# A change to a kernel

A Trainium2 kernel in raw Bass. Each change is traced through the code before it is run; then its result is given, and at the end why.

## The inputs

From the reference program:

~~~python
kernel_name = 'mk_gnn_ffn_d2_gnn_r32_7d6529'
~~~

The reference program's inputs, by name, type and shape:

~~~text
x: float32 [512, 512]
src: int32 [16384]
dst: int32 [16384]
edge_attr_16: float32 [16384, 16]
edge_weight: float32 [16384]
L0_gnn_Wq: float32 [512, 512]
L0_gnn_bq: float32 [512]
L0_gnn_Wk: float32 [512, 512]
L0_gnn_bk: float32 [512]
L0_gnn_Wv: float32 [512, 512]
L0_gnn_bv: float32 [512]
L0_gnn_Wo: float32 [512, 512]
L0_gnn_bo: float32 [512]
L0_gnn_We: float32 [16, 8]
L0_gnn_be: float32 [8]
L0_ffn_router_w: float32 [512, 8]
L0_ffn_router_b: float32 [8]
L0_ffn_gate_up_proj: float32 [8, 512, 2048]
L0_ffn_gate_up_proj_bias: float32 [8, 2048]
L0_ffn_down_proj: float32 [8, 1024, 512]
L0_ffn_down_proj_bias: float32 [8, 512]
L1_gnn_ln_gamma: float32 [512]
L1_gnn_ln_beta: float32 [512]
L1_gnn_cheb_W: float32 [5, 512, 512]
L1_gnn_cheb_b: float32 [512]
L1_gnn_lin_W: float32 [512, 512]
L1_gnn_lin_b: float32 [512]
L1_ffn_Wr: float32 [8, 512]
L1_ffn_br: float32 [8]
L1_ffn_W1: float32 [8, 512, 1024]
L1_ffn_b1: float32 [8, 1024]
L1_ffn_W2: float32 [8, 1024, 512]
L1_ffn_b2: float32 [8, 512]
~~~

## The kernel

This version passes the check below. Parts that the changes do not touch are left out, as marked.

~~~python
from contextlib import ExitStack
import concourse.bass as bass
from concourse import mybir
from concourse.alu_op_type import AluOpType as ALU
ACT = mybir.ActivationFunctionType
F32 = mybir.dt.float32
F16 = mybir.dt.float16
I32 = mybir.dt.int32
U32 = mybir.dt.uint32
AX_X = mybir.AxisListType.X
P = 128
X_SCALE = 16.0
W_SCALE = 256.0
XW_BACK = 1.0 / (X_SCALE * W_SCALE)
# ... lines 15 to 17 left out
B_SCALE = 64.0
LN_EPS = 1e-5
SHARE = 4096.0
class Chain:
    def __init__(self, eng, sem):
        self.eng, self.sem, self.base, self.k = eng, sem, 0, 0
    def add(self, ins):
        self.k += 1
        ins.then_inc(self.sem, 1)
    def link(self, ins):
        self.k += 1
        ins.then_inc(self.sem, 1)
        self.eng.wait_ge(self.sem, self.base + self.k)
def build_network(nc, a, out):
    N, D = a["x"].shape
# ... lines 33 to 39 stand in the diff
    GP = P // GN
    NE = a["router_b"].shape[0]
    J = a["chunks0"].shape[1]
    W = 64
    S = 160
    TAIL = S - P
    MORE = 2 * N // (S + 1)
    PASSES = NE + MORE
# ... lines 48 to 50 left out
    with ctx:
        def sb(name, shape, dt):
            return ctx.enter_context(nc.sbuf_tensor(name, shape, dt))
        def sem(name):
            return ctx.enter_context(nc.semaphore(name))
        KB = 256
        r_stage = sb("r_stage", [P, 24 * KB], F32)
        r_split = sb("r_split", [P, 48 * KB], F32)
        r_gnn = sb("r_gnn", [P, 48 * KB], F32)
        r_work = sb("r_work", [P, 28 * KB], F32)
        r_mid = sb("r_mid", [P, 16 * KB], F32)
        x_sb = sb("x_sb", [P, T, D], F32)
# ... lines 63 to 65 left out
        def view(region, start_kb, n, dt, pattern=None, **sizes):
            per = 2 if dt == F16 else 1
            ap = region[:, int(start_kb * KB):int(start_kb * KB) + n // per]
            if dt != F32:
                ap = ap.bitcast(dt)
            return ap.rearrange(pattern, **sizes) if pattern else ap
        xT_hi = view(r_xT, 0, K * N, F16, "p (k n) -> p k n", k=K)
        xT_lo = view(r_xT, 4, K * N, F16, "p (k n) -> p k n", k=K)
# ... lines 74 to 85 stand in the diff
        qkvo_hi = [view(r_gnn, 8 * m, K * D, F16, "p (k n) -> p k n", k=K) for m in range(4)]
        qkvo_lo = [view(r_gnn, 8 * m + 4, K * D, F16, "p (k n) -> p k n", k=K) for m in range(4)]
        v_sb = view(r_mid, 0, T * D, F32, "p (t d) -> p t d", t=T)
        score = view(r_mid, 8, T * P, F32, "p (t k h) -> p t k h", t=T, k=GN)
        iota_i = view(r_mid, 10, N, F32).bitcast(I32)
        eb_f = view(r_mid, 12, C * H, F32, "p (c h) -> p c h", h=H)
        dl_hot = view(r_gnn, 32, C * GN, F16, "p (c g) -> p c g", g=GN)
        eb_hi = view(r_gnn, 36, C * H, F16, "p (c h) -> p c h", h=H)
# ... lines 94 to 100 stand in the diff
        w_f = view(r_gnn, 47, C, F32)
        src_r = view(r_mid, 8, P, F32)
        dst_r = view(r_mid, 8.5, P, F32)
        rel_r = view(r_mid, 9, P, F32)
        GC = 4
# ... lines 106 to 141 left out
        bk_lo = view(r_work, 4, T * D, F16, "p (t d) -> p t d", t=T)
        xT_f = [view(r_work, 2 * k, N, F32) for k in range(K)]
        out_t = [view(r_work, 16 + 2 * t, D, F32) for t in range(T)]
        iota_n = sb("iota_n", [P, N], F16)
# ... lines 146 to 151 stand in the diff
        base_i = view(r_lap, 3, C, F32)[0:1, :].bitcast(I32)
        flag_f = sb("flag_f", [1, 2], F32)
        flag_i = sb("flag_i", [1, 1], I32)
        src_f = view(r_lap, 0, C, F32)
        dst_f = view(r_lap, 0.5, C, F32)
# ... lines 157 to 172 left out
        cols = sb("cols", [P, 4, K], F32)
        rows = [view(r_mid, 0.5 * i, P, F32) for i in range(2)]
        cb_bc = sb("cb_bc", [P, D], F32)
        lb_bc = sb("lb_bc", [P, D], F32)
        rt_raw = [sb(f"rt_raw{f}", [P, K, NE], F32) for f in range(2)]
        rt_hi = [sb(f"rt_hi{f}", [P, K, NE], F16) for f in range(2)]
        rt_lo = [sb(f"rt_lo{f}", [P, K, NE], F16) for f in range(2)]
        rt_b = [sb(f"rt_b{f}", [P, NE], F32) for f in range(2)]
        cols_of = [2 * J + K, J + K]
        bias = [sb(f"bias{f}", [P, PASSES, cols_of[f]], F32) for f in range(2)]
        bias_sel = [view(r_work, 24, MORE * cols_of[f] * NE, F32, "p (i c e) -> p i c e", i=MORE, c=cols_of[f])
                    for f in range(2)]
        b_out = [view(r_mid, 1 + 2 * f, D, F32)[0:NE, :] for f in range(2)]
# ... lines 186 to 196 left out
        before_me = sb("before_me", [P, P], F16)
# ... lines 198 to 201 left out
        slot_id = sb("slot_id", [P, 2], F32)
# ... lines 203 to 222 left out
        list_f = sb("list_f", [1, 24], F32)
        list_i = [sb(f"list_i{f}", [1, 24], I32) for f in range(2)]
        x_dram = [nc.dram_tensor(f"x_dram{f}", [N + 1 + S, D], F32, kind="Internal").ap() for f in range(2)]
        pb = [ctx.enter_context(nc.psum_tensor(f"pb{i}", [P, 512], F32)) for i in range(8)]
        rows_psum = sem("rows_psum")
        rows_read = sem("rows_read")
        x_in = sem("x_in")
        edges_in = sem("edges_in")
        edge_rows = sem("edge_rows")
        edge_cols = sem("edge_cols")
        base_ready = sem("base_ready")
        attr_in = sem("attr_in")
        wraw_in = [sem(f"wraw_in{m}") for m in range(4)]
        small_in = sem("small_in")
        tables = sem("tables")
        iota_step = sem("iota_step")
        dch = sem("dve_chain")
        ach = sem("act_chain")
# ... lines 241 to 249 stand in the diff
        xlo_ready = sem("xlo_ready")
        qw_hi = sem("qw_hi")
        qw_lo = sem("qw_lo")
        qk_psum = sem("qk_psum")
        qk_ready = sem("qk_ready")
        v_psum = sem("v_psum")
        v_ready = sem("v_ready")
        score_psum = sem("score_psum")
        score_read = sem("score_read")
# ... lines 259 to 279 left out
        lapf_ready = sem("lapf_ready")
        laphi_ready = sem("laphi_ready")
        laplo_ready = sem("laplo_ready")
        rt_split = sem("rt_split")
        rt_split_lo = sem("rt_split_lo")
        rt_psum = sem("rt_psum")
        rt_logit = sem("rt_logit")
        rt_exp = sem("rt_exp")
# ... lines 288 to 293 stand in the diff
        xnhi_ready = sem("xnhi_ready")
# ... lines 295 to 299 left out
        cheb_lo = sem("cheb_lo")
# ... lines 301 to 354 left out
        ex = [Expert(f) for f in range(2)]
        AHEAD = 4
        LAG = 3
        block = ctx.enter_context(nc.Block())
        def bc(ap, pos, n):
            shape = list(ap.shape)
            u = ap.unsqueeze(pos)
            shape.insert(pos, n)
            return u.to_broadcast(shape)
# ... lines 364 to 386 left out
        def _(sp):
            sp.dma_start(x_sb[:, :, :], a["x"].rearrange("(t p) d -> p t d", p=P)).then_inc(x_in, 16)
            for dst, name in ((src_i, "src"), (dst_i, "dst"), (w_f, "edge_weight")):
                sp.dma_start(dst, a[name].rearrange("(c p) -> c p", p=P)).then_inc(edges_in, 16)
            for m, name in enumerate(("Wq", "Wk", "Wv", "Wo")):
                sp.dma_start(w_raw[m].rearrange("p (k n) -> p k n", k=K),
# ... lines 393 to 400 stand in the diff
                    sp.wait_ge(x.whi, e * J + (c - 3))
                    sp.wait_ge(x.wlo, e * J + (c - 3))
                s = chunks[x.f].rearrange("e j p n -> p e j n")[:, bass.ds(w, 1), c:c + 1, :]
                sp.dma_start(x.stage(c), s.rearrange("p e j n -> p (e j n)")).then_inc(x.w_in[c % 4], 16)
            def load_matrix(m):
                sp.dma_start(cheb_raw[m], a["cheb_lin"][m].rearrange("(k p) n -> p k n", p=P)).then_inc(cheb_in[m], 16)
            def keep_x(f):
                rows = x_dram[f][1:N + 1, :].rearrange("(t p) d -> p t d", p=P)
                for t in range(T):
                    sp.dma_start(rows[:, t, :], x_sb[:, t, :]).then_inc(x_kept[f], 16)
                for s, n in enumerate((P, TAIL)):
                    o = N + 1 + s * P
                    sp.dma_start(x_dram[f][o:o + n, :], x_sb[0:n, 0, :]).then_inc(x_kept[f], 16)
# ... lines 414 to 463 left out
        def _(pool):
# ... lines 465 to 471 left out
            nc.gpsimd.affine_select(out=mask[:, :], in_=mask[:, :], compare_op=ALU.is_ge, fill=0.0,
                                    base=0, pattern=[[-GN, GP]], channel_multiplier=1).then_inc(iota_step, 1)
            pool.wait_ge(iota_step, 4)
            nc.gpsimd.affine_select(out=mask[:, :], in_=mask[:, :], compare_op=ALU.is_ge, fill=0.0,
                                    base=GN - 1, pattern=[[GN, GP]], channel_multiplier=-1).then_inc(tables, 1)
            nc.gpsimd.tensor_copy(iota_n[:, :], iota_i).then_inc(tables, 1)
# ... lines 478 to 483 left out
            nc.gpsimd.tensor_copy(slot_id[:, :], slot_i[:, :]).then_inc(tables, 1)
            def inv_sqrt(n):
                pool.wait_ge(var_ready, n + 1)
# ... lines 487 to 500 stand in the diff
            nc.gpsimd.iota(node_i[:, :], pattern=[[P, T]], base=1, channel_multiplier=1).then_inc(rank_step, 1)
# ... lines 502 to 551 left out
        def _(act):
# ... lines 553 to 561 left out
            for f, name in enumerate(("router_w", "WrT")):
                act.dma_start(rt_raw[f][:, :, :], a[name].rearrange("(k p) e -> p k e", p=P)).then_inc(small_in, 16)
            for f, name in enumerate(("down_bias", "b2")):
                act.dma_start(b_out[f], a[name]).then_inc(small_in, 16)
            def x_hi(n):
                for k in range(K):
                    act.wait_ge(xt_psum, K * n + k + 1)
                    nc.scalar.activation(xT_hi[:, k, :], pb[4 + k][:, :], ACT.Copy, scale=X_SCALE)\
                        .then_inc(xhi_ready, 1)
            def node_hi(f):
                act.wait_ge(xn_ready, T * (2 if f == 0 else 4))
                for t in range(T):
                    nc.scalar.activation(xn_hi[:, t, :], xn[:, t, :], ACT.Copy, scale=X_SCALE)\
                        .then_inc(xnhi_ready, 1)
            def weight_hi(x, e, c):
                act.wait_ge(x.w_in[c % 4], e * 32 + (c // 4 + 1) * 16)
# ... lines 578 to 598 stand in the diff
            def sources(i, b, free):
# ... lines 600 to 603 left out
                for c in range(AC):
                    one = bass.ds(i * (2 * GC) + (b * GC + c), 1)
                    nc.scalar.activation(src_off[:, c, :], iota_n[:, :], ACT.Abs, bias=src_neg[:, one])\
                        .then_inc(off_ready, 1)
                for c in range(AC):
                    act.wait_ge(off_ready, i * (2 * AC) + (b * AC + c + 1))
# ... lines 610 to 616 stand in the diff
                for b in range(2):
                    sources(i, b, True)
            act.wait_ge(scatter_psum, 1)
            act.wait_ge(score_psum, T)
# ... lines 621 to 624 left out
            nc.scalar.activation(score, score, ACT.Exp).then_inc(exp_ready, 1)
# ... lines 626 to 649 left out
            def act_hi(x, s, j, early):
# ... lines 651 to 653 left out
                nc.scalar.activation(ah_b[j % 4], ac_b[j % 2], ACT.Copy,
                                     scale=X_SCALE * XW_BACK if x.f == 0 else X_SCALE).then_inc(x.ahi, 1)
            def expert_step(x, e, j, par, first=False):
# ... lines 657 to 662 stand in the diff
                        act.wait_ge(x.act, s - 1)
                    nc.scalar.activation(gl_b[b], x.hid_bank(0, b), ACT.Gelu_apprx_sigmoid,
                                         bias=at_expert(bias[0], e, j), scale=XW_BACK).then_inc(x.gate, 1)
                else:
                    if not (first and j < 2):
                        act.wait_ge(x.alo, s - 1)
                    nc.scalar.activation(ac_b[b], x.hid_bank(0, b), ACT.Gelu, bias=at_expert(bias[1], e, j),
# ... lines 670 to 680 stand in the diff
                    weigh(x, e - 1)
            def turn_in(x, p):
                act.wait_ge(x.down, (p + 1) * J)
                for d in range(2):
                    nc.scalar.activation(yT[:, d, :], out_bank(d), ACT.Identity,
                                         bias=at_expert(bias[x.f], p, x.out_col + d), scale=XW_BACK / SHARE)\
# ... lines 687 to 693 left out
            def gathered_hi(x, e, par):
                for i in range(2):
                    act.wait_ge(x.xg_psum, e * 4 + (i + 1))
                    nc.scalar.activation(xg_hi[par][:, 2 * i:2 * i + 2, :],
                                         pb[4 + i][:, :].rearrange("p (k n) -> p k n", k=2)[:, :, 0:S],
                                         ACT.Copy).then_inc(x.xghi, 1)
            def experts(f):
# ... lines 701 to 711 left out
                    expert_step(x, NE - 1, j, 1)
# ... lines 713 to 718 stand in the diff
                turn_in(x, last)
                weigh(x, last)
                return last
            def cheb_part_hi(n):
                m = CHEB_ORDER[n]
                act.wait_ge(cheb_in[m], 16)
                if m in (2, 1):
                    act.wait_ge(cheb_lo, K * (4 - m))
                elif m == 0:
                    act.wait_ge(laplo_ready, T)
                elif m == K + 1:
                    act.wait_ge(cheb_lo, K * 4)
# ... lines 731 to 763 left out
        def _(dve):
# ... lines 765 to 785 left out
            def x_lo(n):
                for k in range(K):
                    dve.wait_ge(xhi_ready, K * n + k + 1)
                    V.scalar_tensor_tensor(xT_lo[:, k, :], pb[4 + k][:, :], X_SCALE, xT_hi[:, k, :], ALU.mult,
                                           ALU.subtract).then_inc(xlo_ready, 1)
            def node_lo(f):
                for t in range(T):
                    dve.wait_ge(xnhi_ready, T * f + t + 1)
                    V.scalar_tensor_tensor(xn_lo[:, t, :], xn[:, t, :], X_SCALE, xn_hi[:, t, :], ALU.mult,
                                           ALU.subtract).then_inc(xnlo_ready, 1)
            def weight_lo(x, e, c):
# ... lines 797 to 807 stand in the diff
            ch.link(V.tensor_reduce(span[:, 0:1], dst_r, AX_X, ALU.min))
# ... lines 809 to 824 stand in the diff
            V.tensor_copy(base_i[:, :], pb[1][0:1, 0:C])
# ... lines 826 to 831 stand in the diff
            V.tensor_copy(w_l16[:, :], w_lo[:, :])
# ... lines 833 to 894 stand in the diff
                at = bass.ds(i * (2 * GC) + b * GC, GC)
                if windowed:
                    V.tensor_tensor(rel_hot[b], bc(iota_n[:, 0:W], 1, GC), bc(rel_h[:, at], 2, W), ALU.is_equal)\
# ... lines 898 to 921 left out
            dve.wait_ge(score_psum, T)
# ... lines 923 to 926 left out
            with dve.Else():
# ... lines 928 to 934 stand in the diff
                        flat[:, 2 * i:2 * i + 2, :],
                        pb[4 + i][:, :].rearrange("p (t s q) -> p t s q", t=2, s=2)[:, :, s, :],
                        1.0 / EB_SCALE, flat[:, 2 * i:2 * i + 2, :], ALU.mult, ALU.add)
                    ch.link(ins)
            by_head = score.rearrange("p t k h -> p t h k")
            ch.link(V.tensor_reduce(hmax[:, :, :], by_head, AX_X, ALU.max))
            V.tensor_tensor(score, score, bc(hmax[:, :, :], 2, GN), ALU.subtract).then_inc(logits_ready, 1)
# ... lines 942 to 945 left out
            def spread(t):
                if t >= 2:
                    dve.wait_ge(probT_psum, t - 1)
                V.tensor_tensor(prob[t % 2], bc(score[:, t, :, :].rearrange("p k h -> p h k"), 2, GP),
                                bc(bc(mask[:, :], 1, H), 3, GN), ALU.mult).then_inc(prob_ready, 1)
# ... lines 951 to 955 left out
            def project(t):
                dve.wait_ge(proj_psum, t + 1)
                ins = V.scalar_tensor_tensor(x_sb[:, t, :], pb[2 + t % 2][:, :], XW_BACK, x_sb[:, t, :], ALU.mult,
                                             ALU.add)
                ins.then_inc(x1_ready, 1)
# ... lines 961 to 965 left out
            for t in range(T + 2):
                if t < T:
# ... lines 968 to 975 stand in the diff
            ch.link(V.tensor_tensor(dinv[:, :], dinv[:, :], has[:, :], ALU.mult))
            V.tensor_scalar(ndinv[:, :], dinv[:, :], -2.0 * LAP_SCALE, None, ALU.mult)
            for t in range(T):
                V.tensor_scalar(diag[:, t, :], ident[:, :], dinv[:, t:t + 1], None, ALU.mult).then_inc(diag_ready, 1)
# ... lines 980 to 1019 left out
            def find_more(f):
                counts = pb[2][:, 3 * T * NE:(3 * T + 1) * NE]
                for m in range(3):
                    ins = V.tensor_scalar(over[:, m, :], counts, float(S * (m + 1)), None, ALU.is_gt)
                    (ch.add if m < 2 else ch.link)(ins)
            def list_codes(f):
# ... lines 1026 to 1029 left out
                for m in range(3):
                    ins = V.tensor_scalar(step8[:, :, m], code[:, :], NE * (m + 1) - 0.5, None, ALU.is_gt)
                    (ch.add if m < 2 else ch.link)(ins)
                ch.link(V.tensor_reduce(depth[:, :], step8[:, :, :], AX_X, ALU.add))
            def list_experts(f):
                ch.add(V.tensor_scalar(base8[:, :], depth[:, :], float(S), float(S), ALU.mult, ALU.add))
                ch.add(V.tensor_scalar(list_f[:, 0:8], first8[0:1, :], 1.0, None, ALU.min))
                ch.link(V.scalar_tensor_tensor(xe[:, :], depth[:, :], -float(NE), code[:, :], ALU.mult, ALU.add))
                ch.add(V.tensor_reduce(list_f[:, 16:17], list_f[:, 0:8], AX_X, ALU.add))
# ... lines 1039 to 1045 stand in the diff
                ch.link(V.tensor_reduce(placep[:, :, NE:PASSES], xsel[:, :, :, :], AX_X, ALU.add))
                ch.link(V.tensor_tensor(placep[:, :, NE:PASSES], placep[:, :, NE:PASSES], bc(base8[:, 0:MORE], 1, T),
                                        ALU.subtract))
            def list_shares(f):
                ch.link(V.tensor_tensor(xsel[:, :, :, :], bc(comb[:, :, :], 2, MORE), bc(is_xe[:, :, :], 1, T),
                                        ALU.mult))
                ch.link(V.tensor_reduce(combp[:, :, NE:PASSES], xsel[:, :, :, :], AX_X, ALU.add))
                split_shares(NE, PASSES)
# ... lines 1054 to 1061 stand in the diff
                for t in range(T):
                    ins = V.tensor_scalar(to_slot[:, t, :], iota_n[:, 0:S], at_pass(placep, t, e), None,
                                          ALU.is_equal)
                ins.then_inc(x.slot_ready, 1)
# ... lines 1066 to 1098 left out
            def laplacian(t):
                dve.wait_ge(dinv_psum, T)
                V.scalar_tensor_tensor(lap_f[t], adj[:, t, :], ndinv[:, t:t + 1], pb[3][:, :], ALU.mult, ALU.mult)\
                    .then_inc(lapf_ready, 1)
# ... lines 1103 to 1107 left out
            def act_lo(x, s, j):
                dve.wait_ge(x.ahi, s + 1)
                V.scalar_tensor_tensor(al_b[j % 4], ac_b[j % 2], X_SCALE * XW_BACK if x.f == 0 else X_SCALE,
                                       ah_b[j % 4], ALU.mult, ALU.subtract).then_inc(x.alo, 1)
            def expert_step(x, e, j, par, first=False):
# ... lines 1113 to 1118 stand in the diff
                    dve.wait_ge(x.gate, s + 1)
                    V.scalar_tensor_tensor(ac_b[b], x.hid_bank(1, b), at_expert(bias[0], e, J + j), gl_b[b], ALU.add,
# ... lines 1121 to 1127 stand in the diff
                if j == 5:
                    to_slots(x, e + 2)
# ... lines 1130 to 1132 left out
            def experts(f):
# ... lines 1134 to 1139 left out
                for j in range(J):
                    if f == 0 and j < 2:
# ... lines 1142 to 1149 stand in the diff
                        expert_step(x, i * 2 + 1, j, 1)
                    for j in range(J):
# ... lines 1152 to 1157 stand in the diff
                further(dve, n, body)
                last = n + (NE - 1)
# ... lines 1160 to 1167 left out
            def cheb_part_lo(n):
                m = CHEB_ORDER[n]
                for k in range(K):
                    dve.wait_ge(cheb_hi, n * K + k + 1)
                    V.scalar_tensor_tensor(cheb_at(m, k, 1), cheb_raw[m][:, k, :], W_SCALE, cheb_at(m, k, 0), ALU.mult,
                                           ALU.subtract).then_inc(cheb_lo, 1)
# ... lines 1174 to 1234 left out
        def _(pe):
            MM = nc.tensor.matmul
# ... lines 1237 to 1247 left out
            def x_split(n):
                pe.wait_ge(xhi_ready, K * (n + 1))
# ... lines 1250 to 1275 stand in the diff
                    for k in range(K):
                        at = slice(c * P, (c + 1) * P)
# ... lines 1278 to 1283 stand in the diff
                pe.wait_ge(qk_ready, K + t + 1)
                at = slice(t * P, (t + 1) * P)
                for k in range(K):
                    last = mm3(pb[t][:, :], xT_hi[:, k, at], xT_lo[:, k, at], qkvo_hi[2][:, k, :],
# ... lines 1288 to 1301 stand in the diff
                pe.wait_ge(hot_act, i * (2 * AC) + (b + 1) * AC)
                for c in range(GC):
                    if windowed:
                        cols, n = bass.ds(firsts[b * GC + c], W), W
                    else:
                        cols, n = slice(0, N), N
# ... lines 1308 to 1315 left out
            def all_scatter(windowed):
                with pe.Fori(0, C // (2 * GC)) as i:
# ... lines 1318 to 1321 left out
                            max_val=N - W, skip_runtime_bounds_check_because="a minimum with N - W made them")[1]
                    for b in range(2):
                        scatter(i, b, windowed, firsts)
            pe.wait_ge(v_ready, T)
            pe.wait_ge(score_read, 2 * T)
            for t in range(T + 2):
                MM(pb[t][:, :], zeros[:, :], iota_n[:, :], start=True, stop=False, skip_group_check=True)
            narrow = pe.value_load(flag_i[0:1, 0:1], min_val=0, max_val=1)
            with pe.If(narrow):
# ... lines 1331 to 1549 left out
def kernel(**inputs):
# ... lines 1551 to 1555 left out
    E, J, P = 8, 8, 128
    def into(w):
        return w.reshape(E, 4, P, J, P).transpose(0, 3, 2, 1, 4).reshape(E, J, P, 4 * P)
# ... lines 1559 to 1570 stand in the diff
        "gamma": g["L1_gnn_ln_gamma"], "beta": g["L1_gnn_ln_beta"],
        "cheb_lin": _np.concatenate([g["L1_gnn_cheb_W"].transpose(0, 2, 1), g["L1_gnn_lin_W"].T[None]]),
# ... lines 1573 to 1586 left out
~~~

## The check

Each version is built for the chip and then run in the instruction-level simulator with its race detector on. The run must end, and the outputs must be finite and agree with the reference within bounds. A version can fail by a data race, a semaphore race, a deadlock, NaN or inf, wrong values, a read of memory that it has not written, or a refusal by the build. The simulator fills memory that was never written with NaN and refuses most reads of bytes that still belong to an earlier tile. The race detector takes semaphore waits and drains, with what follows from them, as order. Queue order serves between TensorE's matmuls and transposes, except in the row-tile case below; on another engine it does not order a compute instruction's write after an earlier compute instruction's read, whatever the distance. It also counts as data races, when nothing orders them, two engines on one PSUM bank and 32-partition quadrant, reads included; two matmuls from different row tiles of one tiling mode into one bank and quadrant; and two Pool instructions in which different Q7 cores both read or both write the same 16 partitions, the cores being counted from each operand's start partition. A wait on an engine's compute instruction covers its earlier compute instructions. Most reads of SBUF or PSUM bytes last written under another tensor's name are refused, padding included.

## Change 1, to the kernel above

~~~diff
--- before.py
+++ after.py
@@ -33,7 +33,7 @@
     T = N // P
     K = D // P
     C = a["src"].shape[0] // P
-    H, ED = a["WeT"].shape
+    H = a["be"].shape[0]
     HD = D // H
     NG = 32
     GN = N // NG
@@ -74,12 +74,10 @@
         adj = view(r_split, 40, T * N, F32, "p (t n) -> p t n", t=T)
         lap_hi = view(r_lap, 0, T * N, F16, "p (t n) -> p t n", t=T)
         lap_lo = view(r_lap, 4, T * N, F16, "p (t n) -> p t n", t=T)
-        attr = view(r_work, 0, C * ED, F32, "p (c d) -> p c d", d=ED)
-        EC = 8
-        attr_w = [view(r_work, kb, EC * H * ED, F32, "p (c h d) -> p c h d", h=H, d=ED) for kb in (8, 12, 24, 16, 20)]
-        AB = len(attr_w)
+        EC = P // 16
+        attr = view(r_work, 0, C // EC * P, F32, "p (g e) -> p g e", e=P)
         xn = view(r_work, 16, T * D, F32, "p (t d) -> p t d", t=T)
-        score_m = [view(r_work, 4 * b, H * P, F32, "p (h j k) -> p h j k", h=H, j=GP) for b in range(2)]
+        score_m = [view(r_work, 8 + b, T * H // 2 * GN, F32, "p (t h k) -> p t h k", t=T, h=H // 2) for b in range(2)]
         w_raw = [view(r_split, 8 * m, K * D, F32) for m in range(4)]
         qT = view(r_split, 32, K * N, F32, "p (k n) -> p k n", k=K)
         kT = view(r_split, 40, K * N, F32, "p (k n) -> p k n", k=K)
@@ -94,7 +92,7 @@
         eb_lo = view(r_gnn, 38, C * H, F16, "p (c h) -> p c h", h=H)
         bv_bc = view(r_gnn, 40, D, F32)
         bo_bc = view(r_gnn, 42, D, F32)
-        we_bc = view(r_gnn, 44, H * ED, F32, "p (h d) -> p h d", h=H)
+        we_b = view(r_gnn, 44, EC * H, F32)
         be_bc = view(r_gnn, 45, H, F32)
         src_i = view(r_gnn, 46, C, F32).bitcast(I32)
         dst_i = view(r_gnn, 46.5, C, F32).bitcast(I32)
@@ -146,6 +144,7 @@
         ident = sb("ident", [P, P], F32)
         ones = sb("ones", [P, P], F32)
         mask = sb("mask", [P, GP], F32)
+        mask2 = sb("mask2", [P, 2], F32)
         iota_e = sb("iota_e", [P, 8], F32)
         zeros = sb("zeros", [P, P], F16)
         span = sb("span", [C, 3], F32)
@@ -241,9 +240,7 @@
         var_ready = sem("var_ready")
         rstd_ready = sem("rstd_ready")
         xn_ready = sem("xn_ready")
-        attr_mul = sem("attr_mul")
-        eb_sum = sem("eb_sum")
-        edge_bias = sem("edge_bias")
+        eb_psum = sem("eb_psum")
         xt_psum = sem("xt_psum")
         xf_ready = sem("xf_ready")
         xhi_ready = sem("xhi_ready")
@@ -288,6 +285,7 @@
         comb_ready = sem("comb_ready")
         place_psum = sem("place_psum")
         list_ready = sem("list_ready")
+        more_ready = sem("more_ready")
         rank_step = sem("rank_step")
         x_kept = [sem(f"x_kept{f}") for f in range(2)]
         x_back = sem("x_back")
@@ -393,8 +391,7 @@
                              a[name].rearrange("(k p) n -> p k n", p=P)).then_inc(wraw_in[m], 16)
                 if m == 0:
                     sp.dma_start(attr, a["attr"]).then_inc(attr_in, 16)
-                    sp.dma_start(we_bc.rearrange("p h d -> p (h d)"),
-                                 a["WeT"].rearrange("h d -> (h d)").partition_broadcast(P)).then_inc(attr_in, 16)
+                    sp.dma_start(we_b, a["WeB"]).then_inc(attr_in, 16)
             chunks = [a["chunks0"], a["chunks1"]]
             def load_chunk(x, e, w, c):
                 if not (isinstance(e, int) and e == 0 and c < 4):
@@ -487,14 +484,6 @@
                 nc.gpsimd.tensor_tensor(rstd[:, :], var_eps[:, :], neg_half[:, :], ALU.pow).then_inc(rstd_ready, 1)
             pool.wait_ge(tables, 9)
             inv_sqrt(0)
-            pool.wait_ge(attr_in, 32)
-            for i in range(C // EC):
-                if i == 3:
-                    pool.wait_ge(xhi_ready, K)
-                if i >= AB:
-                    pool.wait_ge(eb_sum, i - AB + 1)
-                nc.gpsimd.tensor_tensor(attr_w[i % AB], bc(attr[:, EC * i:EC * (i + 1), :], 2, H), bc(we_bc, 1, EC),
-                                        ALU.mult).then_inc(attr_mul, 1)
             pool.wait_ge(deg_ready, 1)
             nc.gpsimd.tensor_tensor(dinv[:, :], deg[:, :], neg_half[:, :], ALU.pow).then_inc(dinv_pow, 1)
             nc.gpsimd.memset(aux[:, :, :, :], 0.0).then_inc(rank_step, 1)
@@ -578,21 +567,27 @@
                 if not (isinstance(e, int) and e == 0 and c < J):
                     act.wait_ge(x.down, e * J + (c - J + 1))
                 nc.scalar.activation(x.hi(c), x.stage(c), ACT.Copy, scale=W_SCALE).then_inc(x.whi, 1)
-            x_hi(0)
-            for m in range(4):
+            def qkvo_hi_part(m):
                 act.wait_ge(wraw_in[m], 16)
                 nc.scalar.activation(qkvo_hi[m], w_raw[m].rearrange("p (k n) -> p k n", k=K), ACT.Copy,
                                      scale=W_SCALE).then_inc(qw_hi, 1)
-            act.wait_ge(small_in, 16 * 15)
-            for f in range(2):
-                nc.scalar.activation(rt_hi[f][:, :, :], rt_raw[f][:, :, :], ACT.Copy, scale=W_SCALE)\
-                    .then_inc(rt_split, 1)
-            act.wait_ge(rows_read, 1)
-            for i in range(2 * K):
+            def qk_out(i):
                 act.wait_ge(qk_psum, i + 1)
                 dst, c = (qT, i) if i < K else (kT, i - K)
                 nc.scalar.activation(dst[:, c, :], pb[(4 + i) % 8][:, :], ACT.Identity, bias=cols[:, i // K, c:c + 1],
                                      scale=XW_BACK).then_inc(qk_ready, 1)
+            qkvo_hi_part(0)
+            x_hi(0)
+            for m in range(1, 4):
+                qkvo_hi_part(m)
+            act.wait_ge(rows_read, 1)
+            for i in range(K):
+                qk_out(i)
+            for f in range(2):
+                nc.scalar.activation(rt_hi[f][:, :, :], rt_raw[f][:, :, :], ACT.Copy, scale=W_SCALE)\
+                    .then_inc(rt_split, 1)
+            for i in range(K, 2 * K):
+                qk_out(i)
             act.wait_ge(qw_lo, 4)
             for c in range(AHEAD):
                 weight_hi(ex[0], 0, c)
@@ -610,7 +605,7 @@
                     nc.scalar.activation(src_hot[b][:, c, :], src_off[:, c, :], ACT.Relu, bias=ones[:, 0:1],
                                          scale=-1.0).then_inc(hot_act, 1)
             act.wait_ge(base_ready, 1)
-            act.wait_ge(edge_bias, 1)
+            act.wait_ge(eb_psum, 1)
             for b in range(2):
                 sources(0, b, False)
             with act.Fori(1, C // (2 * GC)) as i:
@@ -657,6 +652,11 @@
                 b, s = j % 2, e * J + j
                 if j == 3 and not first:
                     turn_in(x, e - 1)
+                if first and x.f == 0 and j == 2:
+                    act.wait_ge(lapf_ready, T)
+                if first and x.f == 1 and j == 0:
+                    act.wait_ge(cheb_lo, (K + 2) * K)
+                weight_hi(x, e, j + AHEAD)
                 act.wait_ge(x.hid_psum, s + 1)
                 if x.f == 0:
                     if not (first and j < 2):
@@ -670,11 +670,6 @@
                                          scale=XW_BACK).then_inc(x.act, 1)
                 if not (first and j == 0):
                     act_hi(x, s - 1, (j - 1) % J, first and j < 5)
-                if first and x.f == 0 and j == 2:
-                    act.wait_ge(lapf_ready, T)
-                if first and x.f == 1 and j == 0:
-                    act.wait_ge(cheb_lo, (K + 2) * K)
-                weight_hi(x, e, j + AHEAD)
                 if j == 4:
                     gathered_hi(x, e + 1, 1 - par)
                 if j == 6 and not first:
@@ -713,6 +708,7 @@
                 def body(e, par):
                     for j in range(J):
                         expert_step(x, e, j, par)
+                act.wait_ge(more_ready, f + 1)
                 further(act, n, body)
                 last = n + (NE - 1)
                 act_hi(x, last * J + (J - 1), J - 1, False)
@@ -797,11 +793,17 @@
                 dve.wait_ge(x.whi, e * J + (c + 1))
                 V.scalar_tensor_tensor(x.lo(c), x.stage(c), W_SCALE, x.hi(c), ALU.mult, ALU.subtract)\
                     .then_inc(x.wlo, 1)
+            def qkvo_lo_part(m):
+                dve.wait_ge(qw_hi, m + 1)
+                V.scalar_tensor_tensor(qkvo_lo[m].rearrange("p k n -> p (k n)"), w_raw[m], W_SCALE,
+                                       qkvo_hi[m].rearrange("p k n -> p (k n)"), ALU.mult, ALU.subtract)\
+                    .then_inc(qw_lo, 1)
             dve.wait_ge(x_in, 16)
             layernorm(0, xn)
+            qkvo_lo_part(0)
+            x_lo(0)
             dve.wait_ge(edges_in, 48)
             dve.wait_ge(tables, 9)
-            V.tensor_scalar(before_me[:, :], iota_n[:, 0:P], slot_id[:, 0:1], None, ALU.is_gt)
             V.tensor_copy(src_r, src_i)
             ch.link(V.tensor_copy(dst_r, dst_i))
             V.tensor_reduce(span[:, 1:2], dst_r, AX_X, ALU.max)
@@ -809,16 +811,27 @@
             ch.link(V.tensor_scalar(span[:, 0:1], span[:, 0:1], float(N - W), None, ALU.min))
             V.tensor_tensor(span[:, 2:3], span[:, 1:2], span[:, 0:1], ALU.subtract)
             V.tensor_scalar(rel_r, dst_r, span[:, 0:1], None, ALU.subtract).then_inc(edge_rows, 1)
-            x_lo(0)
-            def qkvo_lo_part(m):
-                dve.wait_ge(qw_hi, m + 1)
-                V.scalar_tensor_tensor(qkvo_lo[m].rearrange("p k n -> p (k n)"), w_raw[m], W_SCALE,
-                                       qkvo_hi[m].rearrange("p k n -> p (k n)"), ALU.mult, ALU.subtract)\
-                    .then_inc(qw_lo, 1)
-            qkvo_lo_part(0)
+            V.tensor_scalar(before_me[:, :], iota_n[:, 0:P], slot_id[:, 0:1], None, ALU.is_gt)
+            ch.link(V.tensor_reduce(mask2[:, :], mask[:, :].rearrange("p (j g) -> p g j", g=2), AX_X, ALU.add))
+            ch.link(V.tensor_scalar(mask2[:, :], mask2[:, :], float(HD) ** -0.5, None, ALU.mult))
+            dve.wait_ge(rows_psum, 2)
+            n0, n1 = 2 * NE * J, NE * J
+            V.tensor_copy(cols[:, 0:2, :], pb[2][:, n0 + n1:n0 + n1 + 2 * K].rearrange("p (v k) -> p v k", v=2))
+            V.tensor_scalar(cols[:, 2:4, :], pb[2][:, n0 + n1 + 2 * K:n0 + n1 + 4 * K]
+                            .rearrange("p (v k) -> p v k", v=2), X_SCALE, None, ALU.mult)
+            cols0 = pb[2][:, 0:n0].rearrange("p (e j) -> p e j", e=NE)
+            V.tensor_copy(bias[0][:, 0:NE, 0:J], cols0[:, :, 0:J])
+            V.tensor_scalar(bias[0][:, 0:NE, J:2 * J], cols0[:, :, J:2 * J], 1.0, 1.0 / XW_BACK, ALU.add, ALU.mult)
+            V.tensor_copy(bias[1][:, 0:NE, 0:J], pb[2][:, n0:n0 + n1].rearrange("p (e j) -> p e j", e=NE))
+            for f in range(2):
+                o = n0 + n1 + 4 * K + f * K * NE
+                ins = V.tensor_scalar(bias[f][:, 0:NE, cols_of[f] - K:cols_of[f]],
+                                      pb[2][:, o:o + K * NE].rearrange("p (d e) -> p e d", d=K), 1.0 / SHARE, None,
+                                      ALU.mult)
+            ins.then_inc(rows_read, 1)
             dve.wait_ge(edge_cols, 1)
             V.tensor_copy(src_f[:, :], pb[0][:, 0:C])
-            ch.link(V.tensor_copy(dst_f[:, :], pb[0][:, P:P + C]))
+            V.tensor_copy(dst_f[:, :], pb[0][:, P:P + C])
             V.tensor_copy(rel_h[:, :], pb[0][:, 2 * P:2 * P + C])
             V.tensor_scalar(src_neg[:, :], pb[0][:, 0:C], -1.0, None, ALU.mult)
             ch.link(V.tensor_scalar(w_lo[:, :], pb[0][:, 3 * P:3 * P + C], EDGE_SCALE, None, ALU.mult))
@@ -826,6 +839,7 @@
             ch.link(V.tensor_reduce(flag_f[:, 0:1], pb[1][0:1, P:P + C], AX_X, ALU.max))
             ch.link(V.tensor_scalar(flag_f[:, 1:2], flag_f[:, 0:1], float(W), None, ALU.is_lt))
             V.tensor_copy(flag_i[:, :], flag_f[:, 1:2]).then_inc(base_ready, 1)
+            qkvo_lo_part(1)
             ch.link(V.tensor_copy(w_h16[:, :], w_lo[:, :]))
             ch.link(V.tensor_copy(w_hi[:, :], w_h16[:, :]))
             ch.link(V.tensor_tensor(w_lo[:, :], w_lo[:, :], w_hi[:, :], ALU.subtract))
@@ -833,62 +847,39 @@
             ch.link(V.tensor_copy(dst_i, dst_f[:, :]))
             ch.link(V.tensor_scalar(dst_i, dst_i, GN - 1, None, ALU.bitwise_and))
             ch.link(V.tensor_copy(dl_h[:, :], dst_i))
+            qkvo_lo_part(2)
             ch.link(V.tensor_tensor(dl_hot, bc(iota_n[:, 0:GN], 1, C), bc(dl_h[:, :], 2, GN), ALU.is_equal))
-            qkvo_lo_part(1)
-            EARLY = 4
-            def edge_bias_sum(i):
-                dve.wait_ge(attr_mul, i + 1)
-                V.tensor_reduce(eb_f[:, EC * i:EC * (i + 1), :].rearrange("p c h -> p (c h)"),
-                                attr_w[i % AB].rearrange("p c h d -> p (c h) d"), AX_X, ALU.add).then_inc(eb_sum, 1)
-            for i in range(EARLY):
-                edge_bias_sum(i)
-            dve.wait_ge(small_in, 16 * 15)
-            dve.wait_ge(rows_psum, 2)
-            n0, n1 = 2 * NE * J, NE * J
-            cols0 = pb[2][:, 0:n0].rearrange("p (e j) -> p e j", e=NE)
-            V.tensor_copy(bias[0][:, 0:NE, 0:J], cols0[:, :, 0:J])
-            V.tensor_scalar(bias[0][:, 0:NE, J:2 * J], cols0[:, :, J:2 * J], 1.0, 1.0 / XW_BACK, ALU.add, ALU.mult)
-            V.tensor_copy(bias[1][:, 0:NE, 0:J], pb[2][:, n0:n0 + n1].rearrange("p (e j) -> p e j", e=NE))
+            qkvo_lo_part(3)
             for f in range(2):
-                o = n0 + n1 + 4 * K + f * K * NE
-                V.tensor_scalar(bias[f][:, 0:NE, cols_of[f] - K:cols_of[f]],
-                                pb[2][:, o:o + K * NE].rearrange("p (d e) -> p e d", d=K), 1.0 / SHARE, None, ALU.mult)
-            V.tensor_copy(cols[:, 0:2, :], pb[2][:, n0 + n1:n0 + n1 + 2 * K].rearrange("p (v k) -> p v k", v=2))
-            V.tensor_scalar(cols[:, 2:4, :], pb[2][:, n0 + n1 + 2 * K:n0 + n1 + 4 * K]
-                            .rearrange("p (v k) -> p v k", v=2), X_SCALE, None, ALU.mult).then_inc(rows_read, 1)
-            qkvo_lo_part(2)
-            for i in range(EARLY, C // EC):
-                if i == 6:
-                    ch.link(V.tensor_tensor(x_sb[:, :, :], x_sb[:, :, :], bc(bo_bc, 1, T), ALU.add))
-                if i == 8:
-                    qkvo_lo_part(3)
-                if i == 12:
-                    for f in range(2):
-                        dve.wait_ge(rt_split, f + 1)
-                        V.scalar_tensor_tensor(rt_lo[f][:, :, :].rearrange("p k e -> p (k e)"),
-                                               rt_raw[f][:, :, :].rearrange("p k e -> p (k e)"), W_SCALE,
-                                               rt_hi[f][:, :, :].rearrange("p k e -> p (k e)"), ALU.mult,
-                                               ALU.subtract).then_inc(rt_split_lo, 1)
-                edge_bias_sum(i)
-            dve.wait_ge(eb_sum, C // EC)
-            ch.link(V.tensor_tensor(eb_f, eb_f, bc(be_bc, 1, C), ALU.add))
+                dve.wait_ge(rt_split, f + 1)
+                V.scalar_tensor_tensor(rt_lo[f][:, :, :].rearrange("p k e -> p (k e)"),
+                                       rt_raw[f][:, :, :].rearrange("p k e -> p (k e)"), W_SCALE,
+                                       rt_hi[f][:, :, :].rearrange("p k e -> p (k e)"), ALU.mult,
+                                       ALU.subtract).then_inc(rt_split_lo, 1)
+            ch.link(V.tensor_tensor(x_sb[:, :, :], x_sb[:, :, :], bc(bo_bc, 1, T), ALU.add))
+            dve.wait_ge(eb_psum, 1)
+            half = C // 2
+            for i in range(2):
+                ins = V.tensor_tensor(eb_f[:, half * i:half * (i + 1), :],
+                                      pb[6 + i][:, :].rearrange("p (c h) -> p c h", h=H), bc(be_bc, 1, half), ALU.add)
+                (ch.add if i == 0 else ch.link)(ins)
             ch.link(V.tensor_scalar(eb_hi, eb_f, EB_SCALE, None, ALU.mult))
             ch.link(V.scalar_tensor_tensor(eb_lo, eb_f, EB_SCALE, eb_hi, ALU.mult, ALU.subtract))
             for t in range(T):
                 dve.wait_ge(v_psum, t + 1)
                 V.scalar_tensor_tensor(v_sb[:, t, :], pb[t][:, :], XW_BACK, bv_bc, ALU.mult, ALU.add)\
                     .then_inc(v_ready, 1)
-            for t in range(T):
-                dve.wait_ge(score_psum, t + 1)
-                for i in range(2):
-                    ins = V.tensor_tensor(score_m[t % 2][:, i:H:2, :, :],
-                                          pb[4 + 2 * (t % 2) + i][:, :].rearrange("p (h j k) -> p h j k", h=4, j=GP),
-                                          bc(bc(mask[:, :], 1, 4), 3, GN), ALU.mult)
-                    ins.then_inc(score_read, 1)
-                dve.wait_ge(score_read, 2 * t + 2)
-                ch.link(V.tensor_reduce(score[:, t, :, :].rearrange("p k h -> p h k"),
-                                        score_m[t % 2].rearrange("p h j k -> p h k j"), AX_X, ALU.add))
-            V.memset(flag_f[:, 0:1], 0.0).then_inc(edge_bias, 1)
+            for c in range(AHEAD):
+                weight_lo(ex[0], 0, c)
+            dve.wait_ge(score_psum, T)
+            for i in range(2):
+                both = pb[4 + i][:, :].rearrange("p (t h g k) -> p t h g k", t=T, h=H // 2, g=2)
+                ch.link(V.tensor_scalar(score_m[i].rearrange("p t h k -> p (t h) k"),
+                                        both[:, :, :, 1, :].rearrange("p t h k -> p (t h) k"), mask2[:, 1:2], None,
+                                        ALU.mult))
+                for t in range(T):
+                    V.scalar_tensor_tensor(score[:, t, :, i:H:2].rearrange("p k h -> p h k"), both[:, t, :, 0, :],
+                                           mask2[:, 0:1], score_m[i][:, t, :, :], ALU.mult, ALU.add)                        .then_inc(score_read, 1)
             def one_hots(i, b, free, windowed):
                 if free:
                     dve.wait_ge(hot_used, i * 2 + (b - 1))
@@ -928,7 +919,6 @@
                 all_one_hots(False)
             dve.wait_ge(scatter_psum, 1)
             flat = score.rearrange("p t k h -> p t (k h)")
-            ch.link(V.tensor_scalar(score, score, float(HD) ** -0.5, None, ALU.mult))
             for s in range(2):
                 for i in range(2):
                     ins = V.scalar_tensor_tensor(
@@ -968,8 +958,6 @@
                     spread(t)
                 if 1 <= t <= T:
                     head_lo(t - 1)
-                if t < AHEAD:
-                    weight_lo(ex[0], 0, t)
                 if t >= 2:
                     project(t - 2)
             dve.wait_ge(dinv_pow, 1)
@@ -1039,7 +1027,7 @@
                 ch.add(V.tensor_copy(list_f[:, 8:16], xe[0:1, :]))
                 ch.link(V.tensor_tensor(is_xe[:, :, :], bc(iota_e[:, 0:NE], 1, MORE), bc(xe[:, 0:MORE], 2, NE),
                                         ALU.is_equal))
-                ch.link(V.tensor_copy(list_i[f][:, 0:17], list_f[:, 0:17]))
+                V.tensor_copy(list_i[f][:, 0:17], list_f[:, 0:17]).then_inc(list_ready, 1)
             def list_places(f):
                 ch.link(V.tensor_tensor(xsel[:, :, :, :], bc(placep[:, :, 0:NE], 2, MORE), bc(is_xe[:, :, :], 1, T),
                                         ALU.mult))
@@ -1054,8 +1042,8 @@
             def list_biases(f):
                 ch.link(V.tensor_tensor(bias_sel[f], bc(bias[f][:, 0:NE, :].rearrange("p e c -> p c e"), 1, MORE),
                                         bc(is_xe[:, :, :], 2, cols_of[f]), ALU.mult))
-                V.tensor_reduce(bias[f][:, NE:PASSES, :], bias_sel[f], AX_X, ALU.add).then_inc(list_ready, 1)
-                dve.wait_ge(list_ready, f + 1)
+                V.tensor_reduce(bias[f][:, NE:PASSES, :], bias_sel[f], AX_X, ALU.add).then_inc(more_ready, 1)
+                dve.wait_ge(more_ready, f + 1)
             def to_slots(x, e):
                 if not (isinstance(e, int) and e == 0):
                     dve.wait_ge(x.slots_psum, e)
@@ -1113,6 +1101,7 @@
                 b, s = j % 2, e * J + j
                 if j == 3 and not first:
                     turn_in(x, e - 1)
+                weight_lo(x, e, j + AHEAD)
                 if x.f == 0:
                     if not (first and j < 2):
                         dve.wait_ge(x.alo, s - 1)
@@ -1121,7 +1110,6 @@
                                            ALU.mult).then_inc(x.act, 1)
                 if not (first and j == 0):
                     act_lo(x, s - 1, (j - 1) % J)
-                weight_lo(x, e, j + AHEAD)
                 if j == 4:
                     gathered_lo(x, e + 1, 1 - par)
                     slots_of(x, e + 1)
@@ -1142,8 +1130,8 @@
                         laplacian(2 * j)
                         laplacian(2 * j + 1)
                     expert_step(x, 0, j, 0, True)
-                    if 2 <= j < 7:
-                        (list_codes, list_experts, list_places, list_shares, list_biases)[j - 2](f)
+                    if 2 <= j < 6:
+                        (list_codes, list_experts, list_places, list_shares)[j - 2](f)
                 n = count_more(f, dve)
                 with dve.Fori(0, NE // 2 - 1) as i:
                     for j in range(J):
@@ -1152,6 +1140,8 @@
                         expert_step(x, i * 2 + 2, j, 0)
                 for j in range(J):
                     expert_step(x, NE - 1, j, 1)
+                    if j == 0:
+                        list_biases(f)
                 def body(e, par):
                     for j in range(J):
                         expert_step(x, e, j, par)
@@ -1250,26 +1240,28 @@
                 pe.wait_ge(xlo_ready, K * (n + 1))
             pe.wait_ge(tables, 9)
             transpose_x(0)
-            pe.wait_ge(edge_rows, 1)
-            for n, r in enumerate((src_r, dst_r, rel_r, w_f)):
-                nc.tensor.transpose(pb[0][:, n * P:n * P + C], r, ident[:, :])
-            nc.tensor.transpose(pb[1][0:1, 0:C], span[:, 0:1], ident[:, :])
-            nc.tensor.transpose(pb[1][0:1, P:P + C], span[:, 2:3], ident[:, :]).then_inc(edge_cols, 1)
+            def edges_turn():
+                pe.wait_ge(edge_rows, 1)
+                for n, r in enumerate((src_r, dst_r, rel_r, w_f)):
+                    nc.tensor.transpose(pb[0][:, n * P:n * P + C], r, ident[:, :])
+                nc.tensor.transpose(pb[1][0:1, 0:C], span[:, 0:1], ident[:, :])
+                nc.tensor.transpose(pb[1][0:1, P:P + C], span[:, 2:3], ident[:, :]).then_inc(edge_cols, 1)
+            def rows_turn():
+                pe.wait_ge(small_in, 16 * 15)
+                nr = NE * J + 4 * K
+                nc.tensor.transpose(pb[2][:, 0:P], rows[0][:, :], ident[:, :]).then_inc(rows_psum, 1)
+                nc.tensor.transpose(pb[2][:, P:P + nr], rows[1][0:nr, :], ident[0:nr, 0:nr])
+                for f in range(2):
+                    for d in range(K):
+                        o = P + nr + (f * K + d) * NE
+                        last = nc.tensor.transpose(pb[2][:, o:o + NE], b_out[f][:, d * P:(d + 1) * P],
+                                                   ident[0:NE, 0:NE])
+                last.then_inc(rows_psum, 1)
             x_split(0)
             for m in range(2):
                 pe.wait_ge(qw_hi, m + 1)
                 pe.wait_ge(qw_lo, m + 1)
                 if m == 1:
-                    pe.wait_ge(small_in, 16 * 15)
-                    nr = NE * J + 4 * K
-                    nc.tensor.transpose(pb[2][:, 0:P], rows[0][:, :], ident[:, :]).then_inc(rows_psum, 1)
-                    nc.tensor.transpose(pb[2][:, P:P + nr], rows[1][0:nr, :], ident[0:nr, 0:nr])
-                    for f in range(2):
-                        for d in range(K):
-                            o = P + nr + (f * K + d) * NE
-                            last = nc.tensor.transpose(pb[2][:, o:o + NE], b_out[f][:, d * P:(d + 1) * P],
-                                                       ident[0:NE, 0:NE])
-                    last.then_inc(rows_psum, 1)
                     pe.wait_ge(rows_read, 1)
                     pe.wait_ge(base_ready, 1)
                 for c in range(K):
@@ -1278,6 +1270,15 @@
                         last = mm3(pb[4 * (1 - m) + c][:, :], qkvo_hi[m][:, k, at], qkvo_lo[m][:, k, at],
                                    xT_hi[:, k, :], xT_lo[:, k, :], k == 0, k == K - 1)
                     last.then_inc(qk_psum, 1)
+                    if m == 0 and c == 1:
+                        rows_turn()
+                        edges_turn()
+            pe.wait_ge(attr_in, 32)
+            pe.wait_ge(qk_ready, K)
+            for g in range(C // EC):
+                last = MM(pb[6 + g // 8][:, (g % 8) * EC * H:(g % 8 + 1) * EC * H], attr[:, g, :], we_b,
+                          start=True, stop=True)
+            last.then_inc(eb_psum, 1)
             pe.wait_ge(qw_hi, 3)
             pe.wait_ge(qw_lo, 3)
             for t in range(T):
@@ -1288,14 +1289,14 @@
                                qkvo_lo[2][:, k, :], k == 0, k == K - 1)
                 last.then_inc(v_psum, 1)
             pe.wait_ge(qk_ready, 2 * K)
+            Q = 2 * GN
             for t in range(T):
-                if t >= 2:
-                    pe.wait_ge(score_read, 2 * (t - 1))
-                at = slice(t * P, (t + 1) * P)
-                for h in range(H):
-                    r = slice(HD * (h % 2), HD * (h % 2) + HD)
-                    o = pb[4 + 2 * (t % 2) + h % 2][:, (h // 2) * P:(h // 2 + 1) * P]
-                    last = MM(o, qT[r, h // 2, at], kT[r, h // 2, at], start=True, stop=True)
+                for i in range(P // Q):
+                    at = slice(t * P + Q * i, t * P + Q * (i + 1))
+                    for h in range(H):
+                        r = slice(HD * (h % 2), HD * (h % 2) + HD)
+                        o = pb[4 + h % 2][Q * i:Q * (i + 1), P * t + Q * (h // 2):P * t + Q * (h // 2 + 1)]
+                        last = MM(o, qT[r, h // 2, at], kT[r, h // 2, at], start=True, stop=True)
                 last.then_inc(score_psum, 1)
             def scatter(i, b, windowed, firsts):
                 pe.wait_ge(hot_ready, i * 2 + (b + 1))
@@ -1559,12 +1560,17 @@
     gu, down = g["L0_ffn_gate_up_proj"], g["L0_ffn_down_proj"].reshape(E, J, P, 512)
     chunks0 = _np.concatenate([into(gu[:, :, :J * P]), into(gu[:, :, J * P:]), down], axis=3)
     chunks1 = _np.concatenate([into(g["L1_ffn_W1"]), g["L1_ffn_W2"].reshape(E, J, P, 512)], axis=3)
+    we_b = _np.zeros((8, 16, 8, 8), _np.float32)
+    for i in range(8):
+        we_b[i, :, i, :] = g["L0_gnn_We"]
+    we_b = we_b.reshape(128, 64)
     laid = {
         "x": g["x"], "src": g["src"], "dst": g["dst"], "edge_weight": g["edge_weight"],
-        "attr": g["edge_attr_16"].reshape(-1, 128, 16).transpose(1, 0, 2),
+        "attr": g["edge_attr_16"].reshape(-1, 8, 128, 16).transpose(1, 3, 0, 2).reshape(128, -1, 128),
+        "WeB": we_b,
         "Wq": g["L0_gnn_Wq"], "bq": g["L0_gnn_bq"], "Wk": g["L0_gnn_Wk"], "bk": g["L0_gnn_bk"],
         "Wv": g["L0_gnn_Wv"], "bv": g["L0_gnn_bv"], "Wo": g["L0_gnn_Wo"], "bo": g["L0_gnn_bo"],
-        "WeT": g["L0_gnn_We"].T, "be": g["L0_gnn_be"],
+        "be": g["L0_gnn_be"],
         "router_w": g["L0_ffn_router_w"], "router_b": g["L0_ffn_router_b"],
         "gate_up_bias": g["L0_ffn_gate_up_proj_bias"], "down_bias": g["L0_ffn_down_proj_bias"],
         "chunks0": chunks0, "chunks1": chunks1,
~~~

### Trace

1. Hunks in order.
- H now comes from `be`.
- `attr` is re-laid at r_work 0 and `score_m` moves to r_work 8 and 9. `attr_w` goes, `we_b` replaces `we_bc`, and `mask2` is new.
- Semaphores `attr_mul`, `eb_sum`, `edge_bias` go; `eb_psum`, `more_ready` come.
- SP loads WeB. Pool loses its multiply loop.
- ACT reorders qkvo, x_hi, qk_out and rt_hi, drops a `small_in` wait, and swaps `edge_bias` for `eb_psum`.
- `weight_hi` and `weight_lo` move earlier in `expert_step`; ACT waits `more_ready`.
- DVE is reordered in setup, adds the edge bias from pb[6], pb[7], has new score arithmetic, moves `weight_lo` 0 to 3, and delays `list_biases`.
- PE moves its transposes, adds edge-bias matmuls, and makes 32-row score blocks in pb[4], pb[5].
- The host lays out attr and WeB.

2. Sizes. `pb` has 512 columns, D = 512, K = 4, N = 512, T = 4, H = 8, HD = 64, GN = 16, GP = 8. C is 128: 16 groups of 64 columns fill pb[6] and pb[7], which the halves of `eb_f` read as 64 x 8. attr is 16*128*4 = 8 KiB, r_work 0 to 8. Each `score_m` is 4*4*16*4 = 1 KiB, r_work 8 to 10. They are disjoint.

3. Edge-bias values. Host attr is [i, d, g, p], so partition 16i+d holds feature d of edge (8g+i)*128+p. `we_b[i, :, i, :]` puts We on the block diagonal. `MM(..., attr[:, g, :], we_b)` gives at column 8i+h the sum over d for c = 8g+i. DVE reads pb[6+i] as "(c h)" with c from 64i, which matches. Each matmul is alone in its columns, so a later `start=True` clears only bits that nothing needs. Closed.

4. Edge-bias order. PE has `pe.wait_ge(attr_in, 32)`, the full count of two DMAs, and `qk_ready, K`, so ACT has read pb[4..7] of the Q projection. DVE waits `eb_psum` 1 before reading; `be_bc` is covered because `rows_psum` 2 follows PE's `small_in` 240. In the printed code nothing writes pb[6], pb[7] again before `v_ready`, whose DVE increment follows the reads.

5. Does dropping `small_in` on ACT leave `rt_raw` unordered? ACT waits `rows_read` 1, set by DVE after `rows_psum` 2, set by PE after `small_in` 240. The chain holds. DVE's reads of `bo_bc`, `bv_bc` and `rt_raw` follow the same `rows_psum` wait.

6. Startup deadlock? PE m=0 needs qw_hi 1, qw_lo 1 and the x split. ACT does `qkvo_hi_part(0)` then `x_hi(0)`; DVE does layernorm, `qkvo_lo_part(0)`, `x_lo(0)`. PE after c=1 runs `rows_turn()` then `edges_turn()`; DVE raises `edge_rows` before it waits `rows_psum`, then waits `edge_cols`. PE m=1 waits qw_lo 2, which DVE raises after base_ready, and by then `edge_cols` is done. DVE's wait for `rt_split` needs ACT's qk_out 0 to 3, hence only m=0. qw_lo 3 and 4 come before DVE's `eb_psum` wait. No cycle.

7. Setup banks. Transposes use pb[0], pb[1], pb[2]; m=1 writes pb[0..3] after `rows_read` and `base_ready`, and DVE's reads of pb[0], pb[1] precede the base_ready increment. The unlinked `dst_f` copy is followed by the `w_lo` link before `dst_i` reads it.

8. Score matmuls. For h even, rows 0 to 63 go to pb[4]; for h odd, rows 64 to 127 go to pb[5]. Different row tiles never share a bank. Outputs start at partitions 0, 32, 64, 96 with 32 rows, legal column tile positions. Last trip t=3, i=3, h=7: partitions 96 to 127, columns 384+96 to 512. The writes to pb[4], pb[5] wait `qk_ready` 8, so earlier ACT reads are over. DVE reads after `score_psum` T, and an increment on h=7 covers the earlier matmuls.

9. Score values. `mask2[p, g]` sums mask[p, 2j+g], which is 1 where (p//16)%2 = g, then times HD^-0.5. Columns read (t h g k) as 128t+32h'+16g+k, the same as PE's. Output head is 2h'+i. The other group gives zero times a finite value. The later scale line is gone, so scaling happens once. The multiply reads one PSUM tensor, as does the fused add, whose other tensor is `score_m`. The link between them orders `score_m`.

10. Is the first later read of `score` ordered without that removed link? DVE waits `scatter_psum` 1, PE having waited `score_read` 2T; there are 2*4 = 8 increments. Ordered. The zeroing matmuls of pb[0..5] have the same wait.

11. ACT's `sources` now start after `eb_psum` rather than after the scores. The buffers `src_off`, `src_hot` stand in left-out lines. attr is read by then; whether they touch r_work 8 to 10 or the V and score operands cannot be seen. This stays a residual risk.

12. `weight_lo` 0 to 3 before the scores: does `x.lo` hit qT at r_split 32 to 40? The chunk is 1536 elements, 3 KiB per half, eight slots of two halves: 48 KiB, the size of r_split. Their layout is left out. ACT's `lapf_ready` wait sits at chunk 6, which fits interleaved halves (chunk 6 at 36 to 42 KiB, adj at 40); then chunks 0 to 3 are 0 to 24 KiB, only w_raw, dead after `qw_lo` 4, which ACT waits for before `whi`. An inference, not a proof.

13. `expert_step` moves. At step s ACT waits `x.down` s-3, i.e. steps to s-4. Their `alo` came from DVE three steps back, so hid(s) is not needed. At f=0, DVE's `weight_lo` waits for a `weight_hi` that precedes the gate DVE would await anyway. At f=0, j=2, `lapf_ready` T comes from laplacian calls at DVE j=0 and 1. At f=1, `cheb_lo` 24 belongs to the layer that the experts' input follows. No cycle in printed lines. SP's wait for chunk c-4 is unchanged.

14. `list_ready` now follows `list_i`, whose inputs are linked. Passes from NE on read bias: ACT waits `more_ready` f+1 before `further`, DVE inside `list_biases`. placep for pass 8 is written in the first expert, before `to_slots(x, 8)`. `bias_sel` (3840 bytes at r_work 24) is now written during expert NE-1; other users of those bytes then are left out. ch.link now also runs after the Fori; printed loop lines use no `ch`.

15. Removed waits: Pool's next wait is `deg_ready`, and all three removed semaphores have no printed user left.

16. Nothing printed fails. The riskiest new access is the score matmuls from two row tiles, closed by `pb[4 + h % 2]`; what remains is aliasing of unseen views (steps 11, 12, 14), where a fault would be a data race. A pass is forecast.

Verdict before the run: it passes the check (chance of passing: 76 in 100).

### Result

The version passed the check.

## Why change 1 passed

A near version failed with a data race:

~~~text
PsumBankConflict: PSUM bank conflict (core 0): PE WRITE(pb4) and the earlier PE WRITE(pb4) both use PSUM bank 4, partitions 0-31, and nothing orders them: the earlier instruction is PE instruction #193 and engine PE is only synchronized with PE instructions through #128. PSUM collision: two Tensor Engine matmuls from different row tiles (stationary operands at SBUF partitions 0 and 64, tiling mode 64x32) write the same PSUM bank quadrant (partitions 0-31 and 0-31) without ordering. The PE array runs different row tiles of one tiling mode concurrently; on trn2 this is NRT error 1004 (PSUM_COLLISION) at 4 or more fp32 columns per matmul and silently wrong sums at 1-2 columns.
[cut]
~~~

From that version to this one (the hunks that bear on the fault; 3 others are left out):

~~~diff
--- before.py
+++ after.py
@@ -1293,5 +1296,5 @@
                     for h in range(H):
                         r = slice(HD * (h % 2), HD * (h % 2) + HD)
-                        o = pb[4 + t // 2][Q * i:Q * (i + 1), (t % 2) * H * Q + Q * h:(t % 2) * H * Q + Q * (h + 1)]
+                        o = pb[4 + h % 2][Q * i:Q * (i + 1), P * t + Q * (h // 2):P * t + Q * (h // 2 + 1)]
                         last = MM(o, qT[r, h // 2, at], kT[r, h // 2, at], start=True, stop=True)
                 last.then_inc(score_psum, 1)
~~~

The change cuts each score product into 32-row blocks. `r = slice(HD * (h % 2), HD * (h % 2) + HD)` takes even heads from SBUF partitions 0 to 63 and odd heads from 64 to 127, which are two row tiles. The PE array runs different row tiles concurrently, and the Trainium skill's PSUM page says that two of them may not access one PSUM bank at the same time.

The line that keeps it right is `o = pb[4 + h % 2][Q * i:Q * (i + 1), P * t + Q * (h // 2):P * t + Q * (h // 2 + 1)]`: the head's parity picks both row tile and bank, so even heads write only pb[4] and odd heads only pb[5].

The near version used `pb[4 + t // 2]`, so both parities met in one bank at the same 32 partitions. Its message names stationary operands at partitions 0 and 64, tiling mode 64x32, both writing pb4, partitions 0-31, unordered; likely h=0 and h=1 of t=0, i=0. Different columns do not help, since the rule goes by bank and quadrant.

The kernel before the change kept parities apart with `pb[4 + 2 * (t % 2) + h % 2]`. DVE's reads follow the new layout, and `score_read, 2 * T` matches the eight increments of its 2 x 4 loop.

The trace in hindsight. The forecast was right. Step 8 decided it: "Different row tiles never share a bank", with pb[4] for even h and pb[5] for odd h, is the point on which the near version failed. Steps 9 and 10 recount: 128t + 32(h // 2) + 16g + k matches the DVE pattern, and eight increments meet `2 * T`.

Step 14's "ch.link now also runs after the Fori; printed loop lines use no `ch`" rests on left-out loop helpers. Steps 11, 12 and 14 rest on left-out views; step 12 inferred the chunk layout. The pass settles these doubts for the simulator's run only; the chip was not run.

To carry over. When a change cuts matmuls into smaller blocks whose stationary operands start at different SBUF partitions, check that each row tile of a tiling mode writes its own PSUM bank or quadrant, or that a wait or an explicit drain orders the writes, because disjoint columns of one bank and quadrant do not keep them apart.
